# A change to a kernel

A Trainium2 kernel in raw Bass. Each change is traced through the code before it is run; then its result is given, and at the end why.

## The inputs

From the reference program:

~~~python
kernel_name = 'mk_lm_tower_d1_tok_ids512_r4_daef56'
~~~

The reference program's inputs, by name, type and shape:

~~~text
x: int32 [16, 256]
fside_BS_position: float32 [16, 256]
L0_tok_embeddings: float32 [3072, 128]
L0_tok_centers: float32 [3072]
L0_tok_log_variances: float32 [3072]
L0_attn_W_DQ: float32 [128, 64]
L0_attn_W_UQ: float32 [64, 256]
L0_attn_W_QR: float32 [64, 256]
L0_attn_W_DKV: float32 [128, 128]
L0_attn_W_UK: float32 [128, 64]
L0_attn_W_UV: float32 [128, 128]
L0_attn_W_KR: float32 [128, 64]
L0_attn_W_VR: float32 [128, 512]
L0_attn_W_O: float32 [512, 128]
L0_attn_q_ln_w: float32 [64]
L0_attn_kv_ln_w: float32 [128]
L0_attn_q_head_norm_w: float32 [64]
L0_attn_k_head_norm_w: float32 [64]
L0_ffn_w1: float32 [64, 128, 256]
L0_ffn_b1: float32 [64, 256]
L0_ffn_w2: float32 [64, 256, 128]
L0_ffn_b2: float32 [64, 128]
L0_ffn_router_w: float32 [128, 64]
L0_ffn_router_b: float32 [64]
~~~

## The kernel

This version passes the check below. Parts that the changes do not touch are left out, as marked.

~~~python
from contextlib import ExitStack
import numpy as np
import concourse.bass as bass
from concourse import mybir
F32 = mybir.dt.float32
F32R = mybir.dt.float32r
I32 = mybir.dt.int32
ACT = mybir.ActivationFunctionType
ALU = mybir.AluOpType
AX = mybir.AxisListType
P = 128
BATCH, SEQ, DIM = 16, 256, 128
TOKENS = BATCH * SEQ
TILES = TOKENS // P
# ... lines 15 to 18 left out
HEADS, KV, HD, DN, DR = 8, 2, 64, 32, 32
GROUP = HEADS // KV
# ... lines 21 to 45 left out
NH = HEADS + KV
def after(eng, sem, value):
    if not isinstance(value, int) or value > 0:
        eng.wait_ge(sem, value)
# ... lines 50 to 74 left out
def lm_tower(nc, tok, pos, emb, centers, logvar, w_dq, w_uq, w_qr, w_dkv, w_uk, w_uv, w_kr, w_vr, w_o,
# ... lines 76 to 79 left out
    with ExitStack() as whole:
        scattered = whole.enter_context(nc.semaphore("scattered"))
        rows_back = [whole.enter_context(nc.semaphore(f"rows_back{q}")) for q in range(TILES // QUAD)]
# ... lines 83 to 85 left out
        ident = keep("ident", [P, P])
# ... lines 87 to 90 left out
        with ExitStack() as attention:
            def part(name, shape, dt=F32):
                return attention.enter_context(nc.sbuf_tensor(name, shape, dt))
            w = {
                "latent": part("w_latent", [P, C_COLS]),
                "q": part("w_q", [P, GROUP, KV, HD]),
                "kv": part("w_kv", [P, KV * DN + KV * HD]),
                "out": part("w_out", [P, GROUP, DIM]),
                "q_in": part("wq_in", [P, GROUP, KV, HD]),
                "kv_in": part("wkv_in", [P, KV * DN + KV * HD]),
                "vr_in": part("vr_in", [P, GROUP, KV, HD]),
# ... lines 102 to 104 left out
                "k_scale": part("k_scale", [P, 1]),
# ... lines 106 to 108 left out
            causal = part("causal", [P, P])
# ... lines 110 to 113 left out
            stored = [attention.enter_context(nc.semaphore(f"mixed_stored{k}")) for k in range(HRING)]
            w_loaded = attention.enter_context(nc.semaphore("w_loaded"))
            with ExitStack() as tower:
                flag = tower.enter_context(nc.sbuf_tensor("flag", [1, 1], I32))
                e = embed_buffers(nc, tower)
                npos = tower.enter_context(nc.sbuf_tensor("npos", [P, TILES], F32))
                def load_weights(sp):
                    return load_attention(sp, w, w_loaded, w_dq, w_uq, w_qr, w_dkv, w_uk, w_uv, w_kr, w_vr, w_o,
                                          q_ln, kv_ln, q_hn, k_hn, rope_cos, rope_sin)
                spent, flag_of = embed_by_block(nc, tok, pos, centers, logvar, emb, e, ident, ones, ones_row, causal,
                                                npos, wsum, rsum, source, flag, by_slot, mixed, mixed_rows, stored,
                                                scattered, load_weights)
                embed_general(nc, e, h, ident, npos, wsum, rsum, source, mixed_rows, stored, flag_of, spent)
            with ExitStack() as mid:
                qk = mid.enter_context(nc.sbuf_tensor("qk", [P, TILES, NH, HD], F32))
                v_all = mid.enter_context(nc.sbuf_tensor("v_all", [P, TILES, KV * HD], F32))
                rms = mid.enter_context(nc.sbuf_tensor("rms", [P, TILES, NH], F32))
                qkn = mid.enter_context(nc.sbuf_tensor("qkn", [P, 2, NH, HD], F32))
                v_s = mid.enter_context(nc.sbuf_tensor("v_s", [P, 2, 2, KV * HD], F32))
                q_t = mid.enter_context(nc.sbuf_tensor("q_t", [P, 2, GROUP, P], F32))
                k_t = mid.enter_context(nc.sbuf_tensor("k_t", [P, 2, SEQ], F32))
                neg_max = mid.enter_context(nc.sbuf_tensor("neg_max", [P, 4, HEADS], F32))
                rowsum = mid.enter_context(nc.sbuf_tensor("rowsum", [P, 4, HEADS], F32))
# ... lines 137 to 146 stand in the diff
            x_lo = last.enter_context(nc.sbuf_tensor("x_lo", [P, TOKENS], F32R))
            comb_t = last.enter_context(nc.sbuf_tensor("comb_t", [EXPERTS, TOKENS], F32))
            f = expert_buffers(nc, last)
            loader = ExpertLoads(f, comb_rows, w1, b1, w2, b2_rev)
            route(nc, h, ident, ones_row, router_rev, router_b_rev, mv, rstd, x_hi, x_lo, comb_t, comb_rows, f, loader)
            experts(nc, h, ident, x_hi, x_lo, comb_t, f, loader, out)
def load_attention(sp, w, loaded, w_dq, w_uq, w_qr, w_dkv, w_uk, w_uv, w_kr, w_vr, w_o, q_ln, kv_ln, q_hn, k_hn,
                   rope_cos, rope_sin):
    def load(to, source):
        sp.dma_start(to, source).then_inc(loaded, 16)
        issued.append(to)
    issued = []
    half = DR // 2
    load(w["latent"][:, C_Q:C_KV], w_dq)
    load(w["latent"][:, C_KV:C_KR], w_dkv)
    load(w["latent"][:, C_KR:C_RES], w_kr)
    load(w["kv_in"][:, 0:KV * DN], w_uk)
    load(w["kv_in"][:, KV * DN:], w_uv)
    for lat in (slice(0, LQ), slice(LQ, 2 * LQ)):
        load(w["qln"][lat, :], q_ln.rearrange("(p a) -> p a", a=1))
    load(w["kvln"][:], kv_ln.rearrange("(p a) -> p a", a=1))
    for g in range(KV):
        heads_of = slice(g * GROUP, (g + 1) * GROUP)
        cols = slice(heads_of.start * DN, heads_of.stop * DN)
        wide = slice(heads_of.start * HD, heads_of.stop * HD)
        rows = slice(g * HD, (g + 1) * HD)
        load(w["vr_in"][:, :, g, :], w_vr[:, wide].rearrange("k (j d) -> k j d", d=HD))
        load(w["out"][rows, :, :], w_o[wide, :].rearrange("(j d) n -> d j n", d=HD))
        for lat in (slice(0, LQ), slice(LQ, 2 * LQ)):
            load(w["q_in"][lat, :, g, 0:DN], w_uq[:, cols].rearrange("k (j n) -> k j n", n=DN))
            load(w["q_in"][lat, :, g, DN:HD], w_qr[:, cols].rearrange("k (j n) -> k j n", n=DR))
# ... lines 178 to 184 left out
def embed_buffers(nc, ctx):
    def sb(name, shape):
        return ctx.enter_context(nc.sbuf_tensor(name, shape, F32))
# ... lines 188 to 192 left out
def embed_by_block(nc, tok, pos, centers, logvar, emb, e, ident, ones, ones_row, causal, npos, wsum, rsum, source, flag,
# ... lines 194 to 197 left out
    with ExitStack() as ctx:
        def sb(name, shape, dt=F32):
            return ctx.enter_context(nc.sbuf_tensor("b_" + name, shape, dt))
        def sem(name):
            handle = ctx.enter_context(nc.semaphore("b_" + name))
            numbers.append(handle.num)
            return handle
# ... lines 205 to 216 left out
        earlier = sb("earlier", [P, P])
# ... lines 218 to 230 left out
        square = sb("square", [P, 2, QUAD, P])
# ... lines 232 to 283 left out
        block = ctx.enter_context(nc.Block(name="by_block"))
# ... lines 285 to 287 left out
        @block.sync
# ... lines 289 to 314 left out
        @block.gpsimd
        def _(pool):
            pool.memset(ident[:], 0.0).then_inc(consts, 1)
# ... lines 318 to 326 left out
            pool.affine_select(out=ident[:], in_=ident[:], compare_op=ALU.not_equal, fill=1.0, base=0,
# ... lines 328 to 334 left out
            pool.affine_select(out=causal[:], in_=zeros[:], compare_op=ALU.is_ge, fill=MASKED, base=0,
# ... lines 336 to 343 left out
        @block.scalar
        def _(act):
            act.wait_ge(blocks_in, 32)
            act.activation(block_exp[:], blocks[:, 1, :], ACT.Exp, scale=-1.0).then_inc(block_expd, 1)
            def squares(q):
# ... lines 349 to 351 left out
                for k in range(QUAD):
                    t = q * QUAD + k
                    last = act.activation(square[:, q % 2, k, :], of_tile(q, k)[:, 0:P], ACT.Square,
# ... lines 355 to 365 left out
            for i in range(LOADS):
# ... lines 367 to 369 left out
                act.activation(gauss_t[:, i % 2], ps_g[:, i % 2, :], ACT.Copy).then_inc(copied, 1)
            load_flag(act, "act")
        @block.vector
        def _(dve):
# ... lines 374 to 422 left out
            for q in range(QUADS):
# ... lines 424 to 427 left out
                for k in (0, 2):
                    prec = ps_g[:, 2 * b + k // 2, :].rearrange("p (k a j) -> p k a j", k=2, a=2)[:, :, 1, :]
                    last = dve.tensor_tensor(z[:, b, k:k + 2, :], square[:, b, k:k + 2, :], prec, ALU.mult)
# ... lines 431 to 452 left out
            dve.tensor_tensor(edge_diag[:], ident[0:BLOCKS, 0:BLOCKS].unsqueeze(1).broadcast_to([BLOCKS, 3, BLOCKS]),
# ... lines 454 to 482 left out
        @block.tensor
        def _(pe):
            pe.wait_ge(masks, 3)
            pe.wait_ge(abs_ready, 1)
            pe.transpose(ps_a[:, 0:TILES], tok_f[:], ident[0:TILES, 0:TILES])
            pe.transpose(ps_a[:, TILES:2 * TILES], abs_rows[:], ident[0:TILES, 0:TILES]).then_inc(pos_turned, 1)
# ... lines 489 to 509 left out
            def turn(i):
# ... lines 511 to 513 left out
                for s in range(QUAD):
                    last = pe.transpose(ps_g[:, i % 2, s * P:(s + 1) * P], gauss_s[:, i * QUAD + s, :], ident[:])
# ... lines 516 to 533 left out
def embed_general(nc, e, h, ident, npos, wsum_out, rsum_out, source, mixed_rows, stored, flag_of, spent):
# ... lines 535 to 537 left out
    with ExitStack() as ctx:
        def sb(name, shape, dt=F32):
            return ctx.enter_context(nc.sbuf_tensor("g_" + name, shape, dt))
        def sem(name):
            return ctx.enter_context(nc.semaphore("g_" + name))
# ... lines 543 to 564 left out
        block = ctx.enter_context(nc.Block(name="g_embed"))
# ... lines 566 to 570 left out
        @block.scalar
        def _(act):
            def square(t, r):
                if in_range(t, TILES):
                    after(act, chosen, t - (RING - 1))
                    act.activation(z[:, r, :], cent[:], ACT.Square, bias=npos[:, bass.ds(t, 1)]).then_inc(squared, 1)
# ... lines 577 to 580 left out
            def copy_out(t, k):
                if in_range(t, TILES):
                    act.wait_ge(turned, t * PARTS + (k + 1))
                    after(act, product, (t - 1) * PARTS + (k + 1))
                    act.activation(gauss_t[:, k], ps_t[k][:], ACT.Copy).then_inc(copied, 1)
            def step(t, r):
                copy_out(t - 3, 0)
                square(t, r)
# ... lines 589 to 599 left out
        @block.gpsimd
# ... lines 601 to 610 left out
        @block.vector
# ... lines 612 to 645 left out
        @block.tensor
        def _(pe):
            def turn(t, r, k):
                if in_range(t, TILES):
                    pe.wait_ge(chosen, t + 1)
                    after(pe, copied, (t - 1) * PARTS + (k + 1))
                    for c in range(PC):
                        at = (k * PC + c) * P
                        last = pe.transpose(ps_t[k][:, c, :], gauss[:, r, at:at + P], ident[:])
                    last.then_inc(turned, 1)
            def multiply(t, b, k):
                if in_range(t, TILES):
                    if k == 0:
                        after(pe, tile_done, t - 1)
                    pe.wait_ge(copied, t * PARTS + (k + 1))
                    for c in range(PC):
                        last = pe.matmul(ps_h[:, b, 0:DIM], gauss_t[:, k, c, :], table[:, k * PC + c, :],
                                         start=(k == 0 and c == 0), stop=(k == PARTS - 1 and c == PC - 1))
                    last.then_inc(product, 1)
            def step(t, r):
                for k in range(PARTS):
                    turn(t, r, k)
                    multiply(t - 1, (r - 1) % 2, k)
            def body(pe):
                repeat(pe, step, TILES, RING)
# ... lines 671 to 677 stand in the diff
    half = DR // 2
    K_NOPE, V_AT = slice(0, KV * DN), slice(KV * DN, KV * (DN + HD))
    W_RES = slice(C_KR, C_COLS)
    RES_COLS = C_COLS - C_KR
    KR_AT, RES_AT = slice(0, KV * DR), slice(KV * DR, RES_COLS)
    KV_COLS = KV * (DN + HD)
    SS_KV, SS_Q = 2 * P, 2 * P + QUAD
    with ExitStack() as ctx:
        def sb(name, shape, dt=F32):
            return ctx.enter_context(nc.sbuf_tensor("p_" + name, shape, dt))
        def sem(name):
            return signals.enter_context(nc.semaphore("p_" + name))
        vr_t = sb("vr_t", [P, GROUP, DIM])
        eps_w = sb("eps_w", [P, TILES])
        stats = sb("stats", [P, QUAD, 6])
        mean_var = sb("mean_var", [P, 2, QUAD, 2])
        var_eps = sb("var_eps", [P, 2, QUAD])
        x_root = sb("x_root", [P, 2, QUAD])
        rstd = sb("rstd", [P, 2, QUAD])
        shift = sb("shift", [P, 2, QUAD])
        warm = sb("warm", [P, 1])
# ... lines 699 to 711 left out
        sq = sb("sq", [P, 4, NH, HD])
        hs = sb("hs", [P, 2, QUAD, NH])
        h_root = sb("h_root", [P, QUAD, NH])
        ps_xkv = ctx.enter_context(nc.psum_tensor("p_ps_xkv", [P, 512], F32))
        ps_cqs = ctx.enter_context(nc.psum_tensor("p_ps_cqs", [P, 512], F32))
        ps_rkv = ctx.enter_context(nc.psum_tensor("p_ps_rkv", [P, SLOTS_OF, 512], F32))
        ps_q = ctx.enter_context(nc.psum_tensor("p_ps_q", [P, SLOTS_OF, 512], F32))
        vr_turned = sem("vr_turned")
        vr_copied = sem("vr_copied")
        m_ready = sem("m_ready")
        w_ready = sem("w_ready")
        dve_step = sem("dve_step")
        var_ready = sem("var_ready")
        x_rooted = sem("x_rooted")
        ln_ready = sem("ln_ready")
        x_normed = sem("x_normed")
        x_turned = sem("x_turned")
        x_copied = sem("x_copied")
        c_ready = sem("c_ready")
        c_copied = sem("c_copied")
        ss_ready = sem("ss_ready")
        kv_mean_ready = sem("kv_mean_ready")
# ... lines 734 to 740 stand in the diff
        hs_ready = sem("hs_ready")
        h_rooted = sem("h_rooted")
        def tile_of(n):
            return n // QUAD * QUAD + ORDER[n % QUAD]
        def both(n):
            first = tile_of(n)
            return slice(first, first + 3, 2)
        def both_in_quad(n):
            return slice(ORDER[n % QUAD], ORDER[n % QUAD] + 3, 2)
        def square(act, n):
            if in_range(n, TILES):
                act.wait_ge(roped, n + 2)
                after(act, head_sums, n - 2)
                act.activation(sq[:, n % 4:n % 4 + 2], qk[:, both(n)], ACT.Square).then_inc(squared, 2)
        def root_heads(act, q):
            if in_range(q, QUADS):
                act.wait_ge(hs_ready, q + 1)
                act.activation(h_root[:], hs[:, q % 2], ACT.Sqrt).then_inc(h_rooted, 1)
        def sum_up(dve, n):
            if in_range(n, TILES):
                dve.wait_ge(squared, n + 2)
                dve.tensor_reduce(hs[:, n // QUAD % 2, both_in_quad(n), :], sq[:, n % 4:n % 4 + 2], AX.X, ALU.add
                                  ).then_inc(head_sums, 2)
        def head_means(dve, q):
            if in_range(q, QUADS):
                b = q % 2
                dve.wait_ge(head_sums, (q + 1) * QUAD)
                dve.scalar_tensor_tensor(out=hs[:, b, :, 0:HEADS], in0=hs[:, b, :, 0:HEADS], scalar=1.0 / HD,
                                         in1=eps_q[:, b].unsqueeze(2).broadcast_to([P, QUAD, HEADS]),
                                         op0=ALU.mult, op1=ALU.add)
                dve.tensor_scalar(hs[:, b, :, HEADS:NH], hs[:, b, :, HEADS:NH], 1.0 / HD, RMS_EPS, ALU.mult,
                                  ALU.add).then_inc(hs_ready, 1)
        def head_rms(dve, q):
            if in_range(q, QUADS):
                dve.wait_ge(h_rooted, q + 1)
                dve.reciprocal(rms[:, q * QUAD:(q + 1) * QUAD, :], h_root[:]).then_inc(rms_ready, 1)
        @block.gpsimd
# ... lines 778 to 784 left out
        @block.scalar
        def _(act):
            def root_x(q):
                if in_range(q, QUADS):
                    act.wait_ge(var_ready, q + 1)
                    act.activation(x_root[:, q % 2], var_eps[:, q % 2], ACT.Sqrt).then_inc(x_rooted, 1)
            def norm_x(q):
                if in_range(q, QUADS):
                    act.wait_ge(ln_ready, q + 1)
                    after(act, x_turned, q)
                    for k in range(QUAD):
                        last = act.activation(xn[:, k, :], h[:, q * QUAD + k, :], ACT.Identity,
                                              scale=rstd[:, q % 2, k:k + 1], bias=shift[:, q % 2, k:k + 1])
                    last.then_inc(x_normed, 1)
            def copy_x(q):
                if in_range(q, QUADS):
                    act.wait_ge(x_turned, q + 1)
                    act.activation(x_t[:, q % 2], ps_xkv[:], ACT.Copy).then_inc(x_copied, 1)
            def copy_c(q):
                if in_range(q, QUADS):
                    act.wait_ge(c_ready, q + 1)
                    after(act, ss_ready, q)
                    act.activation(ckv_sq[:], ps_xkv[:], ACT.Square)
                    act.activation(cq_sq[:], ps_cqs[:, 0:2 * P], ACT.Square)
                    act.activation(cq_t[:, q % 2], ps_cqs[:, 0:2 * P], ACT.Copy)
                    act.activation(ckv_t[:, q % 2], ps_xkv[:], ACT.Copy).then_inc(c_copied, 1)
            def root_kv(q):
                if in_range(q, QUADS):
                    act.wait_ge(kv_mean_ready, q + 1)
                    act.activation(kv_root[:], kv_mean[:], ACT.Sqrt).then_inc(kv_rooted, 1)
            def copy_tile(n):
                if in_range(n, TILES):
                    t, b, k = tile_of(n), n % SLOTS_OF, ORDER[n % QUAD]
                    rms_of = kv_rms[:, n // QUAD % 2, k:k + 1]
                    k_nope = ps_rkv[:, b, RES_COLS:RES_COLS + KV_COLS][:, K_NOPE].rearrange("p (n d) -> p n d", d=DN)
                    k_rope = ps_rkv[:, b, KR_AT].rearrange("p (n d) -> p n d", d=DR)
                    act.wait_ge(products, n + 1)
                    act.wait_ge(kv_ready, n // QUAD + 1)
                    act.activation(qk[:, t, 0:HEADS, :], ps_q[:, b, :].rearrange("p (n d) -> p n d", d=HD), ACT.Copy)
                    act.activation(qk[:, t, HEADS:NH, 0:DN], k_nope, ACT.Copy, scale=rms_of)
                    act.activation(qk[:, t, HEADS:NH, DN:HD], k_rope, ACT.Copy)
                    act.activation(v_all[:, t, :], ps_rkv[:, b, RES_COLS:RES_COLS + KV_COLS][:, V_AT], ACT.Copy,
                                   scale=rms_of).then_inc(tile_copied, 1)
            act.activation(warm[:], wsum[:, 0:1], ACT.Sqrt)
            root_x(0)
            norm_x(0)
            copy_x(0)
            root_x(1)
# ... lines 833 to 851 stand in the diff
            def statistics(q):
                if in_range(q, QUADS):
                    b, at = q % 2, slice(q * QUAD, (q + 1) * QUAD)
                    dve.wait_ge(rows_back[q], 16 * QUAD)
                    for k in range(QUAD):
                        last = dve.bn_stats(stats[:, k, :], h[:, q * QUAD + k, :])
                    link(last)
                    for k in range(QUAD):
                        last = dve.bn_aggr(mean_var[:, b, k, :], stats[:, k, :])
                    link(last)
                    dve.tensor_tensor(var_eps[:, b], mean_var[:, b, :, 1], eps_w[:, at], ALU.add
                                      ).then_inc(var_ready, 1)
            def deviations(q):
                if in_range(q, QUADS):
                    b = q % 2
                    dve.wait_ge(x_rooted, q + 1)
                    link(dve.reciprocal(rstd[:, b], x_root[:, b]))
                    dve.scalar_tensor_tensor(out=shift[:, b], in0=mean_var[:, b, :, 0], scalar=-1.0, in1=rstd[:, b],
                                             op0=ALU.mult, op1=ALU.mult).then_inc(ln_ready, 1)
            def latent_means(q):
                if in_range(q, QUADS):
                    after(dve, hs_ready, q - 1)
                    dve.wait_ge(ss_ready, q + 1)
                    dve.tensor_scalar(eps_q[:, q % 2], ps_cqs[:, SS_Q:SS_Q + QUAD], RMS_EPS / LQ, RMS_EPS * RMS_EPS,
                                      ALU.mult, ALU.add)
                    dve.tensor_scalar(kv_mean[:], ps_cqs[:, SS_KV:SS_KV + QUAD], 1.0 / LKV, RMS_EPS, ALU.mult, ALU.add
                                      ).then_inc(kv_mean_ready, 1)
            def latent_rms(q):
                if in_range(q, QUADS):
                    dve.wait_ge(kv_rooted, q + 1)
                    dve.reciprocal(kv_rms[:, q % 2], kv_root[:]).then_inc(kv_ready, 1)
# ... lines 883 to 889 stand in the diff
            def rotate(n):
                if in_range(n, TILES):
                    parity = tile_of(n) % 2
                    pair = qk[:, both(n)]
# ... lines 894 to 899 stand in the diff
                                      ALU.mult)
                    link(dve.tensor_tensor(turned_cos[:], pair[:, :, :, DN:HD], cos, ALU.mult))
                    dve.tensor_tensor(pair[:, :, :, DN:HD], turned_cos[:], turned_sin[:], ALU.add).then_inc(roped, 2)
            link(dve.scalar_tensor_tensor(out=eps_w[:], in0=wsum[:], scalar=LN_EPS, in1=wsum[:], op0=ALU.mult,
                                          op1=ALU.mult))
            for k in range(2):
                for g in range(2):
                    mark(dve.memset(halves[g * LQ:(g + 1) * LQ, k:k + 1], float(g == k)))
            dve.wait_ge(w_loaded, 16 * LOADS_OF_ATTENTION)
            dve.tensor_scalar(w["q"][:], w["q_in"][:], w["qln"][:, 0:1], None, ALU.mult)
            dve.tensor_scalar(w["kv"][:], w["kv_in"][:], w["kvln"][:, 0:1], None, ALU.mult)
            dve.scalar_tensor_tensor(out=w["k_scale"][:], in0=w["hn"][:, 0:1], scalar=float(HD) ** -0.5,
                                     in1=w["hn"][:, 1:2], op0=ALU.mult, op1=ALU.mult)
            dve.wait_ge(vr_turned, 1)
            dve.tensor_copy(vr_t[:].rearrange("p j d -> p (j d)"), ps_q[:, 0, :]).then_inc(vr_copied, 1)
            dve.wait_ge(m_ready, 1)
            dve.tensor_copy(w["latent"][:, C_RES:C_COLS], ps_rkv[:, 0, 0:DIM]).then_inc(w_ready, 1)
            statistics(0)
            deviations(0)
# ... lines 919 to 944 stand in the diff
            pe.wait_ge(w_loaded, 16 * LOADS_OF_ATTENTION)
            for j in range(GROUP):
                last = pe.transpose(ps_q[:, 0, j * P:(j + 1) * P], w["vr_in"][:, j].rearrange("k g d -> k (g d)"),
                                    ident[:])
            last.then_inc(vr_turned, 1)
            pe.wait_ge(vr_copied, 1)
            for j in range(GROUP):
                last = pe.matmul(ps_rkv[:, 0, 0:DIM], vr_t[:, j, :], w["out"][:, j, :], start=(j == 0),
                                 stop=(j == GROUP - 1))
            last.then_inc(m_ready, 1)
            def turn_x(q):
                if in_range(q, QUADS):
                    pe.wait_ge(x_normed, q + 1)
                    after(pe, c_copied, q)
                    for k in range(QUAD):
                        last = pe.transpose(ps_xkv[:, k * P:(k + 1) * P], xn[:, k, :], ident[:])
                    last.then_inc(x_turned, 1)
            def latents(q):
                if in_range(q, QUADS):
                    pe.wait_ge(x_copied, q + 1)
                    after(pe, kv_mean_ready, q)
                    for g in range(2):
                        pe.matmul(ps_cqs[g * LQ:(g + 1) * LQ, 0:2 * P], w["latent"][:, C_Q:C_KV],
                                  x_t[:, q % 2, g * 2 * P:(g + 1) * 2 * P], start=True, stop=True)
                    pe.matmul(ps_xkv[:], w["latent"][:, C_KV:C_KR], x_t[:, q % 2], start=True, stop=True
                              ).then_inc(c_ready, 1)
            def sums(q):
                if in_range(q, QUADS):
                    pe.wait_ge(c_copied, q + 1)
                    for k in range(QUAD):
                        pe.matmul(ps_cqs[:, SS_KV + k:SS_KV + k + 1], ckv_sq[:, k * P:(k + 1) * P], ones[:, 0:1], start=True, stop=True)
                    for k in range(2):
                        last = pe.matmul(ps_cqs[:, SS_Q + k:SS_Q + k + 3:2], cq_sq[:, k * P:(k + 1) * P], halves[:],
                                         start=True, stop=True)
                    last.then_inc(ss_ready, 1)
            def pair(n):
                if in_range(n, TILES):
                    b = n // QUAD % 2
# ... lines 983 to 988 stand in the diff
                        rows = slice(m * LQ, (m + 1) * LQ)
                        pe.matmul(ps_q[:, (n + m) % SLOTS_OF, :], cq_t[rows, b, k % 2 * P:(k % 2 + 1) * P],
                                  w["q"][rows].rearrange("k j g d -> k (j g d)"), start=True, stop=True)
                    for m in range(2):
                        k, slot = ORDER[(n + m) % QUAD], (n + m) % SLOTS_OF
                        at = slice(k * P, (k + 1) * P)
                        pe.matmul(ps_rkv[:, slot, 0:RES_COLS], x_t[:, b, at], w["latent"][:, W_RES], start=True,
                                  stop=True)
                        pe.matmul(ps_rkv[:, slot, RES_COLS:RES_COLS + KV_COLS], ckv_t[:, b, at], w["kv"][:],
                                  start=True, stop=True).then_inc(products, 1)
            turn_x(0)
            for s in range(QUADS + 1):
                first = (s - 1) * QUAD
                pair(first)
                latents(s)
                pair(first + 2)
                sums(s)
                turn_x(s + 1)
        def last_head_sums(dve):
            sum_up(dve, TILES - 2)
            head_means(dve, QUADS - 1)
        def last_head_roots(act):
            root_heads(act, QUADS - 1)
# ... lines 1012 to 1018 stand in the diff
    with ExitStack() as ctx:
        def sb(name, shape, dt=F32):
            return ctx.enter_context(nc.sbuf_tensor(name, shape, dt))
        def sem(name):
            return signals.enter_context(nc.semaphore(name))
        sm = sb("sm", [P, 4, HEADS, SEQ])
        p_t = sb("p_t", [P, 2, HEADS, P])
        o_t = sb("o_t", [P, GROUP, P])
        stats = sb("a_stats", [P, 6])
        mv_ring = sb("a_mv_ring", [P, 4, 2])
        warm = sb("a_warm", [P, 1])
        ps_qy = ctx.enter_context(nc.psum_tensor("ps_qy", [P, GROUP, P], F32))
        ps_ko = ctx.enter_context(nc.psum_tensor("ps_ko", [P, GROUP, P], F32))
        ps_s = ctx.enter_context(nc.psum_tensor("ps_s", [P, HEADS, SEQ], F32))
        ps_p = ctx.enter_context(nc.psum_tensor("ps_p", [P, HEADS, P], F32))
        qk_normed = sem("qk_normed")
        q_turned = sem("q_turned")
        k_turned = sem("k_turned")
        q_copied = sem("q_copied")
        k_copied = sem("k_copied")
        scored = sem("scored")
# ... lines 1040 to 1065 left out
        @block.scalar
        def _(act):
            def copy_k(u, r):
                if in_range(u, UNITS):
                    q, s = r % 2, r // 2 % 2
                    act.wait_ge(k_turned, u + 1)
                    act.activation(k_t[:, s, q * P:(q + 1) * P], ps_ko[:, 0, :], ACT.Copy, scale=k_scale[:, 0:1]
                                   ).then_inc(k_copied, 1)
            def copy_p(u, r, k):
                if in_range(u, UNITS):
                    act.wait_ge(p_turned, blocks_before(u, r) + k + 1)
                    act.activation(p_t[:, k], ps_p[:], ACT.Copy).then_inc(p_copied, 1)
            def exps(u, r, heads_of):
                if in_range(u, UNITS):
# ... lines 1080 to 1085 left out
                    if HEADS - 1 in heads_of:
                        last.then_inc(exp_done, 1)
            def copy_mv(u):
                if in_range(u, UNITS):
                    act.wait_ge(mv_ready, u + 4)
                    act.activation(mv[:, bass.ds(u, 4), :], mv_ring[:], ACT.Copy).then_inc(mv_copied, 1)
            def step(u, r):
# ... lines 1093 to 1096 left out
                exps(u - 2, (r - 2) % 4, range(FIRST_EXPS, HEADS))
# ... lines 1098 to 1106 left out
        @block.gpsimd
        def _(pool):
            def norm_qk(u, r):
                if in_range(u, UNITS):
                    after(pool, q_turned, u - 1)
                    pool.tensor_tensor(qkn[:, r % 2], qk[:, u], rms[:, bass.ds(u, 1), :]
                                       .rearrange("p a n -> p (a n)").unsqueeze(2).broadcast_to([P, NH, HD]),
                                       ALU.mult).then_inc(qk_normed, 1)
            def copy_v(u, r):
                if in_range(u, UNITS):
                    q, s = r % 2, r // 2 % 2
                    after(pool, mixed, u - 2 - q)
                    pool.tensor_copy(v_s[:, s, q, :], v_all[:, u, :]).then_inc(v_ready, 1)
            def norm_p(u, r):
                if in_range(u, UNITS):
                    keys = (r % 2 + 1) * P
                    pool.wait_ge(rinv_ready, u + 1)
                    pool.tensor_tensor(sm[:, r, :, 0:keys], sm[:, r, :, 0:keys],
                                       rinv[:, r, :].unsqueeze(2).broadcast_to([P, HEADS, keys]), ALU.mult
# ... lines 1126 to 1130 left out
            pool.wait_ge(rms_ready, 1)
# ... lines 1132 to 1134 left out
        @block.vector
        def _(dve):
            def copy_q(u, r):
                if in_range(u, UNITS):
                    dve.wait_ge(q_turned, u + 1)
                    dve.tensor_copy(q_t[:, r % 2], ps_qy[:]).then_inc(q_copied, 1)
# ... lines 1141 to 1152 left out
            def mask(u, r):
                if in_range(u, UNITS):
                    q = r % 2
                    dve.wait_ge(scored, u + 1)
                    if q:
                        after(dve, p_turned, blocks_before(u - 4, r) + q + 1)
                    dve.tensor_tensor(sm[:, r, :, q * P:(q + 1) * P], ps_s[:, :, q * P:(q + 1) * P],
                                      causal[:].unsqueeze(1).broadcast_to([P, HEADS, P]), ALU.add
# ... lines 1161 to 1170 left out
            def statistics(u, slot):
                if in_range(u, UNITS):
# ... lines 1173 to 1176 left out
                    if slot == 0:
                        after(dve, mv_copied, u // 4)
# ... lines 1179 to 1194 left out
        @block.tensor
        def _(pe):
            def project_out(u):
                if in_range(u, UNITS):
                    pe.wait_ge(o_copied, u + 1)
                    for j in range(GROUP):
                        last = pe.matmul(ps_qy[:, 0, :], o_t[:, j, :], w_out[:, j, :], start=(j == 0),
                                         stop=(j == GROUP - 1))
                    last.then_inc(y_ready, 1)
            def turn_p(u, r, k):
                if in_range(u, UNITS):
                    if k == 0:
                        pe.wait_ge(p_normed, u + 1)
                    after(pe, p_copied, blocks_before(u, r) + k)
                    for n in range(HEADS):
                        last = pe.transpose(ps_p[:, n, :], sm[:, r, n, k * P:(k + 1) * P], ident[:])
                    last.then_inc(p_turned, 1)
            def turn_q(u, r):
                if in_range(u, UNITS):
                    after(pe, y_added, u - 5)
                    after(pe, q_copied, u)
                    for j in range(GROUP):
                        last = pe.transpose(ps_qy[:, j, :], qkn[:, r % 2, KV * j:KV * (j + 1), :]
                                            .rearrange("p n d -> p (n d)"), ident[:])
                    last.then_inc(q_turned, 1)
            def turn_k(u, r):
                if in_range(u, UNITS):
                    pe.wait_ge(qk_normed, u + 1)
                    after(pe, o_copied, u - 5)
                    after(pe, k_copied, u)
                    pe.transpose(ps_ko[:, 0, :], qkn[:, r % 2, HEADS:NH, :].rearrange("p n d -> p (n d)"), ident[:]
                                 ).then_inc(k_turned, 1)
            def mix(u, r):
                if in_range(u, UNITS):
# ... lines 1229 to 1235 left out
                    for k in range(q + 1):
                        for g in range(KV):
                            at = slice(g * HD, (g + 1) * HD)
                            last = pe.matmul(ps_ko[at, :, :].rearrange("p j q -> p (j q)"), v_s[:, s, k, at],
# ... lines 1240 to 1242 left out
            def score(u, r):
                if in_range(u, UNITS):
                    q, s = r % 2, r // 2 % 2
                    pe.wait_ge(q_copied, u + 1)
                    pe.wait_ge(k_copied, u + 1)
                    after(pe, masked, u)
                    for n in (n for pair in range(GROUP) for n in (pair, pair + GROUP)):
                        at = slice(n // GROUP * HD, (n // GROUP + 1) * HD)
                        last = pe.matmul(ps_s[:, n, 0:(q + 1) * P], q_t[at, q, n % GROUP, :],
                                         k_t[at, s, 0:(q + 1) * P], start=True, stop=True)
                    last.then_inc(scored, 1)
            def step(u, r):
                v = u - 4
                turn_p(v, r, 0)
                turn_k(u + 1, (r + 1) % 4)
                score(u, r)
                if r % 2:
                    turn_p(v, r, 1)
                project_out(u - 5)
                mix(v, r)
                turn_q(u + 1, (r + 1) % 4)
# ... lines 1264 to 1269 stand in the diff
    QUADS = TILES // QT
    with ExitStack() as ctx:
        def sb(name, shape, dt=F32):
            return ctx.enter_context(nc.sbuf_tensor(name, shape, dt))
        def sem(name):
            return ctx.enter_context(nc.semaphore(name))
        rw = sb("rw", [P, EXPERTS])
        rb = sb("rb", [1, EXPERTS])
        shifted = sb("r_shifted", [P, TILES])
        root = sb("r_root", [P, TILES])
        shift = sb("r_shift", [P, TILES])
        warm = sb("r_warm", [P, 1])
        xn = sb("r_xn", [P, 2, QT, DIM])
        x_s = sb("x_s", [P, 2, GT])
        neg_max = sb("r_neg_max", [P, 2, QT])
        e1 = sb("e1", [P, 2, QT, EXPERTS])
        s1 = sb("s1", [P, 2, QT])
        neg_s1 = sb("neg_s1", [P, QT])
        neg_r1 = sb("neg_r1", [P, 2, QT])
        neg_p = sb("neg_p", [P, 2, QT, EXPERTS])
        e2 = sb("e2", [P, 2, QT, EXPERTS])
# ... lines 1291 to 1320 left out
        block = ctx.enter_context(nc.Block(name="route"))
# ... lines 1322 to 1325 left out
        @block.sync
# ... lines 1327 to 1342 left out
        @block.scalar
        def _(act):
            act.wait_ge(var_eps, 1)
            act.activation(root[:], shifted[:], ACT.Sqrt).then_inc(rooted, 1)
            def norm(q):
                if in_range(q, QUADS):
                    act.wait_ge(ln_ready, 1)
                    after(act, turned, q - 1)
# ... lines 1351 to 1355 left out
            def copy_x(q):
                if in_range(q, QUADS):
                    b = q % 2
                    act.wait_ge(turned, q + 1)
                    after(act, x_used, q - 1)
                    act.activation(x_s[:, b], ps_x[:, b], ACT.Copy).then_inc(x_copied, 1)
                    act.activation(x_hi[:, cols(q)], ps_x[:, b], ACT.Copy).then_inc(hi_ready, 1)
# ... lines 1363 to 1378 left out
            def weigh(q):
                if in_range(q, QUADS):
                    b = q % 2
                    act.wait_ge(r2_ready, q + 1)
                    after(act, comb_turned, q - 1)
                    for k in range(QT):
                        last = act.activation(comb[:, b, k, :], top[:, b, k, :], ACT.Copy, scale=r2[:, b, k:k + 1])
                    last.then_inc(comb_ready, 1)
            def copy_comb(q):
                if in_range(q, QUADS):
                    act.wait_ge(comb_turned, q + 1)
                    act.activation(comb_t[:, cols(q)], ps_c[0:EXPERTS, q % 2], ACT.Copy).then_inc(comb_copied, 1)
# ... lines 1391 to 1405 left out
        @block.gpsimd
# ... lines 1407 to 1413 left out
        @block.vector
        def _(dve):
# ... lines 1416 to 1465 left out
            for q in range(QUADS):
                maximum(q + 1)
                after(dve, comb_ready, q - 1)
                choose(q)
                probabilities(q + 1)
        @block.tensor
        def _(pe):
            pe.wait_ge(loads, 32)
            def turn_x(q):
                if in_range(q, QUADS):
                    pe.wait_ge(normed, q + 1)
                    after(pe, hi_ready, q - 1)
                    for k in range(QT):
                        last = pe.transpose(ps_x[:, q % 2, k * P:(k + 1) * P], xn[:, q % 2, k, :], ident[:])
                    last.then_inc(turned, 1)
            def logit(q):
                if in_range(q, QUADS):
                    b = q % 2
                    after(pe, exp_one, q - 1)
# ... lines 1485 to 1491 left out
            def turn_comb(q):
                if in_range(q, QUADS):
                    after(pe, comb_copied, q - 1)
                    pe.wait_ge(comb_ready, q + 1)
                    for k in range(QT):
                        last = pe.transpose(ps_c[0:EXPERTS, q % 2, k * P:(k + 1) * P], comb[:, q % 2, k, :], ident[:])
# ... lines 1498 to 1506 left out
def expert_buffers(nc, ctx):
    def sb(name, shape, dt=F32):
        return ctx.enter_context(nc.sbuf_tensor(name, shape, dt))
    def sem(name):
        return ctx.enter_context(nc.semaphore(name))
# ... lines 1512 to 1548 left out
def experts(nc, h, ident, x_hi, x_lo, comb_t, f, loader, out):
# ... lines 1550 to 1556 left out
    with ExitStack() as ctx:
        def sb(name, shape, dt=F32):
            return ctx.enter_context(nc.sbuf_tensor(name, shape, dt))
        def sem(name):
            return ctx.enter_context(nc.semaphore(name))
# ... lines 1562 to 1583 left out
        block = ctx.enter_context(nc.Block(name="experts"))
        y_tokens = out.rearrange("b s d -> (b s) d").rearrange("(w t p) d -> w p t d", w=SWEEPS, p=P)
        @block.sync
# ... lines 1587 to 1609 left out
        @block.gpsimd
# ... lines 1611 to 1620 left out
        @block.scalar
        def _(act):
# ... lines 1623 to 1628 left out
            def high(S, r, reuse):
# ... lines 1630 to 1632 left out
                act.activation(s_hi[:, r % RING], scaled[:, r % RING], ACT.Copy).then_inc(hi_ready, 1)
            act.activation(warm[:], ident[:, 0:1], ACT.Gelu)
            act.wait_ge(y_added, GROUPS)
            with act.Fori(0, SWEEPS) as w:
# ... lines 1637 to 1646 left out
                for g in range(GROUPS):
                    hold(act, summed, start + (STEPS - GROUPS + g + 1))
                    act.activation(y_t[:, g, :], ps_y[:, g, :], ACT.Copy).then_inc(y_copied, 1)
        @block.vector
# ... lines 1651 to 1686 left out
        @block.tensor
        def _(pe):
            pe.wait_ge(b1_in, 16)
            for c in range(HC):
                last = pe.transpose(ps_h[:, 0, 0, c * EXPERTS:(c + 1) * EXPERTS], b1_rows[:, c * P:(c + 1) * P],
                                    ident[0:EXPERTS, 0:EXPERTS])
# ... lines 1693 to 1696 left out
            def first(S, e, w, r, reuse):
# ... lines 1698 to 1719 left out
            with pe.Fori(0, SWEEPS) as w:
                start = w * STEPS
                for r in range(BODY):
# ... lines 1723 to 1726 left out
                    first(start + r, w * EXPERTS + r // GROUPS, w, r, r >= 2)
# ... lines 1728 to 1730 left out
                with pe.Fori(1, STEPS // BODY) as i:
                    for r in range(BODY):
                        at = start + i * BODY
                        second(at + (r - LAG), (r - LAG) % BODY, False)
                        first(at + r, w * EXPERTS + i * WRING + r // GROUPS, w, r, True)
                for r in range(LAG):
                    second(start + (STEPS - LAG + r), BODY - LAG + r, True)
                for g in range(GROUPS):
                    pe.wait_ge(y_copied, w * GROUPS + (g + 1))
                    for t in range(GTILES):
                        last = pe.transpose(ps_h[:, g // HC, g % HC, t * P:(t + 1) * P],
                                            y_t[:, g, t * P:(t + 1) * P], ident[:])
# ... lines 1743 to 1779 left out
~~~

## The check

Each version is built for the chip and then run in the instruction-level simulator with its race detector on. The run must end, and the outputs must be finite and agree with the reference within bounds. A version can fail by a data race, a semaphore race, a deadlock, NaN or inf, wrong values, a read of memory that it has not written, or a refusal by the build. The simulator fills memory that was never written with NaN and refuses most reads of bytes that still belong to an earlier tile.

## Change 1, to the kernel above

~~~diff
--- before.py
+++ after.py
@@ -137,10 +137,11 @@
                 rinv = mid.enter_context(nc.sbuf_tensor("rinv", [P, 4, HEADS], F32))
                 rms_ready = mid.enter_context(nc.semaphore("rms_ready"))
                 res_added = mid.enter_context(nc.semaphore("res_added"))
+                tile_copied = mid.enter_context(nc.semaphore("tile_copied"))
                 block = mid.enter_context(nc.Block(name="front_attend"))
                 last_heads = front(nc, block, mid, h, ident, ones, w, w_loaded, wsum, rsum, source, mixed_rows, stored, rows_back,
-                                   qk, v_all, rms, rms_ready, res_added)
-                attend(nc, block, mid, h, ident, causal, w["out"], w["k_scale"], qk, v_all, rms, rms_ready, res_added,
+                                   qk, v_all, rms, rms_ready, res_added, tile_copied)
+                attend(nc, block, mid, h, ident, causal, w["out"], w["k_scale"], qk, v_all, rms, rms_ready, res_added, tile_copied,
                        qkn, v_s, q_t, k_t, neg_max, rowsum, rinv, mv, *last_heads)
         with ExitStack() as last:
             x_hi = last.enter_context(nc.sbuf_tensor("x_hi", [P, TOKENS], F32R))
@@ -671,7 +672,7 @@
                 step(TILES, 0)
             engine_program(pe, "pe", body)
 def front(nc, block, signals, h, ident, ones, w, w_loaded, wsum, rsum, source, mixed_rows, stored, rows_back, qk, v_all,
-          rms, rms_ready, res_added):
+          rms, rms_ready, res_added, tile_copied):
     QUADS = TILES // QUAD
     ORDER = (0, 2, 1, 3)
     SLOTS_OF = 3
@@ -734,7 +735,6 @@
         kv_rooted = sem("kv_rooted")
         kv_ready = sem("kv_ready")
         products = sem("products")
-        tile_copied = sem("tile_copied")
         roped = sem("roped")
         squared = sem("squared")
         head_sums = sem("head_sums")
@@ -833,19 +833,18 @@
             norm_x(1)
             for s in range(QUADS + 1):
                 first = (s - 1) * QUAD
-                square(act, first - 2)
                 copy_tile(first)
                 copy_tile(first + 1)
+                copy_c(s)
                 root_heads(act, s - 2)
-                copy_c(s)
                 copy_tile(first + 2)
                 copy_tile(first + 3)
-                square(act, first)
+                root_x(s + 2)
                 copy_x(s + 1)
                 root_kv(s)
-                root_x(s + 2)
+                square(act, first)
                 norm_x(s + 2)
-            square(act, TILES - 2)
+                square(act, first + 2)
         @block.vector
         def _(dve):
             mark, settle, link = chain(dve, dve_step, 0)
@@ -883,7 +882,7 @@
             def residual(n):
                 if in_range(n, TILES):
                     t = tile_of(n)
-                    dve.wait_ge(tile_copied, n + 1)
+                    dve.wait_ge(products, n + 1)
                     dve.scalar_tensor_tensor(out=h[:, t, :], in0=h[:, t, :], scalar=rsum[:, t:t + 1],
                                              in1=ps_rkv[:, n % SLOTS_OF, RES_AT], op0=ALU.mult, op1=ALU.add
                                              ).then_inc(res_added, 1)
@@ -894,6 +893,7 @@
                     cos = w["cos"][:, parity:parity + 1, :].unsqueeze(1).broadcast_to([P, 2, NH, DR])
                     sin = w["sin"][:, parity:parity + 1, :].unsqueeze(1).broadcast_to([P, 2, NH, DR])
                     after(dve, roped, n)
+                    dve.wait_ge(tile_copied, n + 2)
                     dve.tensor_tensor(turned_sin[:, :, :, 0:half], pair[:, :, :, DN + half:HD], sin[:, :, :, 0:half],
                                       ALU.mult)
                     dve.tensor_tensor(turned_sin[:, :, :, half:DR], pair[:, :, :, DN:DN + half], sin[:, :, :, half:DR],
@@ -919,26 +919,25 @@
             statistics(1)
             deviations(1)
             latent_means(0)
-            latent_rms(0)
             statistics(2)
             deviations(2)
+            latent_rms(0)
             for s in range(1, QUADS + 1):
                 first = (s - 1) * QUAD
-                sum_up(dve, first - 4)
+                residual(first)
+                residual(first + 1)
                 sum_up(dve, first - 2)
                 head_means(dve, s - 2)
-                residual(first)
-                residual(first + 1)
                 rotate(first)
                 statistics(s + 2)
                 head_rms(dve, s - 2)
                 residual(first + 2)
                 residual(first + 3)
                 latent_means(s)
+                deviations(s + 2)
                 rotate(first + 2)
                 latent_rms(s)
-                deviations(s + 2)
-            sum_up(dve, TILES - 4)
+                sum_up(dve, first)
             settle()
         @block.tensor
         def _(pe):
@@ -983,6 +982,7 @@
                     if n == 0:
                         pe.wait_ge(w_ready, 1)
                     pe.wait_ge(c_copied, n // QUAD + 1)
+                    after(pe, tile_copied, n + 2 - SLOTS_OF)
                     after(pe, res_added, n + 2 - SLOTS_OF)
                     for m in range(2):
                         k = ORDER[(n + m) % QUAD]
@@ -1012,7 +1012,7 @@
         def last_head_rms(dve):
             head_rms(dve, QUADS - 1)
         return last_head_sums, last_head_roots, last_head_rms
-def attend(nc, block, signals, h, ident, causal, w_out, k_scale, qk, v_all, rms, rms_ready, res_added, qkn, v_s, q_t,
+def attend(nc, block, signals, h, ident, causal, w_out, k_scale, qk, v_all, rms, rms_ready, res_added, tile_copied, qkn, v_s, q_t,
            k_t, neg_max, rowsum, rinv, mv, last_head_sums, last_head_roots, last_head_rms):
     UNITS = 2 * BATCH
     FIRST_EXPS = 5
@@ -1264,6 +1264,7 @@
             turn_k(0, 0)
             turn_q(0, 0)
             pe.wait_ge(res_added, TILES)
+            pe.wait_ge(tile_copied, TILES)
             all_steps(pe, step)
 def route(nc, h, ident, ones_row, router_rev, router_b_rev, mv, rstd, x_hi, x_lo, comb_t, comb_rows, f, loader):
     QT = GT // P
~~~

### Trace

1. The hunks in order.
 - Caller: `tile_copied` is created in `mid` and passed to `front` and `attend`; its creation inside `front` goes.
 - ACT loop: `copy_c(s)` now precedes `root_heads`, `root_x(s + 2)` precedes `copy_x(s + 1)`, and the squares become `square(first)` and `square(first + 2)` in the same trip (`sq`, `squared`, `roped`).
 - `residual` waits on `products`, not `tile_copied` (`ps_rkv`, `h`).
 - `rotate` gains `dve.wait_ge(tile_copied, n + 2)` (`qk`).
 - DVE loop: new order of residuals, `sum_up`, `deviations`, `latent_rms`.
 - PE `pair` gains a wait on `tile_copied`.
 - `attend`, PE: extra wait `tile_copied >= TILES`.

2. The semaphore. `sem` in `front` entered its semaphores into `signals`, which is `mid`, so lifetime and count do not change. Only the last activation of `copy_tile` increments it, by 1 per tile, from ACT. All its waits are monotone `wait_ge` thresholds. Nothing clears it in the printed lines.

3. Slots of `ps_rkv` and `ps_q`, three each. `pair(n)` writes slots `n % 3` and `(n + 1) % 3`, last used by tiles n-3 and n-2. It therefore needs n-1 tiles finished; `n + 2 - SLOTS_OF` is n-1.
 - n=0 asks for nothing, n=2 for 1, n=4 for 3, n=30 for 29.
 - Formerly `res_added` implied `tile_copied`; now ACT's reads of both tensors and DVE's read of `ps_rkv` each have their own wait. Reuse is closed.

4. Does `residual` read ready data? `products` is incremented on the second `ps_rkv` matmul of each tile, and the residual-column matmul precedes it on PE, where the Trainium skill says matmuls complete in program order. `products >= n + 1` suffices for `RES_AT`.
 - It writes `h[:, t]`, which `norm_x` reads on ACT. `pair(n)` waits `c_copied >= n // QUAD + 1`, and that `copy_c` follows `norm_x` of the same quad through `x_normed`, `turn_x`, `copy_x` and `latents`. Closed.

5. Do two engines now read one bank together? After `products` reaches n+1, DVE reads `ps_rkv[:, n % 3, RES_AT]` and ACT's `copy_tile(n)` reads the same slot for k and v. Nothing orders the pair.
 - No bytes change: these are two reads, and the column ranges are disjoint (`RES_AT` against `KR_AT` and the KV columns).
 - The Trainium skill's PSUM page says two engines on one bank and quadrant collide, reads against reads included. ACT first copies 512 columns of `ps_q`, so DVE's 128-column read usually ends earlier; that is timing, not order.
 - As a memory race there is no writer. Whether the simulator counts read against read as a bank conflict cannot be told from the printed lines. This stays an open risk.

6. `rotate(n)` covers tiles `tile_of(n)` and that plus 2: n=0 gives 0 and 2, n=2 gives 1 and 3. Those are copies n and n+1, so `tile_copied >= n + 2` covers both before `pair` is read or written. `square(n)` waits `roped >= n + 2`, which follows.

7. Prologue, for a cycle.
 - ACT s=0: `copy_c(0)` needs `latents(0)`, which needs `copy_x(0)`, already issued. `root_x(2)` needs `var_ready >= 3`, from `statistics(2)`.
 - DVE reaches that after `latent_means(0)`, which needs `sums(0)`, which needs `copy_c(0)`.
 - `deviations(2)` needs `root_x(2)`; `latent_rms(0)` needs `root_kv(0)`, which ACT reaches after `copy_x(1)`, and that needs only `turn_x(1)`. `norm_x(2)` has `ln_ready` 3 by then. No cycle.

8. Trip s=1, first=0.
 - PE `pair(0)` gives products 2. DVE residuals 0 and 1 raise `res_added` to 2. ACT copies tiles 0 and 1 with `kv_ready` 1 from the prologue.
 - `rotate(0)` needs `tile_copied` 2. `pair(2)` needs both counters at 1. ACT copies 2 and 3. `root_x(3)` needs `statistics(3)`, after `rotate(0)`.
 - `copy_x(2)` needs `turn_x(2)`, behind `sums(1)`. `root_kv(1)` needs `latent_means(1)`, behind residuals 2 and 3.
 - `square(0)` needs roped 2. `deviations(3)` needs `root_x(3)`, earlier on ACT; `norm_x(3)` then runs. `square(2)` needs roped 4 from `rotate(2)`. `sum_up(0)` needs squared 2.

9. Trip s=2, first=4.
 - Residuals 4 and 5 need `pair(4)`: both counters at 3, true after s=1. `sum_up(2)` needs squared 4, from the end of ACT s=1.
 - `head_means(0)` needs `head_sums` 4, and has it. `root_heads(0)` follows `copy_c(2)`, which needs `latents(2)`: `kv_mean_ready` 2 and `x_copied` 3 both come from s=1. `head_rms(0)` then passes.
 - `pair(6)` needs counts of 5. `latent_means(2)` needs `hs_ready` 1, given by `head_means(0)`.
 No wait points to a later item on its own engine.

10. Trip s=8, first=28, with 32 tiles and eight quads. `pair(28)` needs 27 and `pair(30)` needs 29. `sum_up(26)` and `head_means(6)` run, then `sum_up(28)` at the end; `sum_up(30)` remains for `last_head_sums`, as named. `square(28)` and `square(30)` both run inside the loop. Out-of-range calls fall through.

11. Reused small buffers.
 - `sq`: `square(first)` waits `head_sums >= first - 2`, from `sum_up(first - 4)` at the end of the previous trip; `square(first + 2)` waits for `first`, from `sum_up(first - 2)` in this trip. For n=4 and 6 these are 2 and 4.
 - `hs`: `sum_up(first)` overwrites quad s-3, whose root was awaited by `head_rms(s - 3)` at trip s-1.
 - `rstd`, `shift`: `deviations(s + 2)` waits for `root_x(s + 2)`, after `norm_x(s)` on ACT.
 - `kv_rms`: `latent_rms(s)` waits for `root_kv(s)`, after the copies of trip s.
 - `kv_mean`: `latent_means(s)` follows `latent_rms(s - 1)`, which awaited the root.
 - `eps_q`: guarded by `hs_ready >= q - 1`.
 - `x_t`: `copy_x(s + 1)` waits for `turn_x(s + 1)`, behind both pairs on PE.
 All hold.

12. Entry to `attend`. Its PSUM tensors take over the banks `front` releases. The first turns precede the waits: if `ps_qy` and `ps_ko` fall on the `ps_xkv` and `ps_cqs` banks, the last readers are `copy_c(7)`, required by `pair(28)`, and `latent_means(7)`, before residual 28, required by `pair(30)` through `res_added` 29. Scores wait for both counters at 32. For the first quad, `v_all` and `qk` reach Pool through `rms_ready`, which follows squared, roped and `tile_copied`. The front-end tail order (last squares, then `sum_up(28)`) is as before.

13. Weighing. Every dependency that `residual` carried through `tile_copied` has an explicit replacement in `rotate`, `pair` and `attend`, and the reordered loops have no cycle. The riskiest new access is DVE's read of `ps_rkv` beside ACT's read of the same bank; as a byte race it closes because neither writes, and reuse closes on `after(pe, tile_copied, n + 2 - SLOTS_OF)` together with `after(pe, res_added, n + 2 - SLOTS_OF)`. Forecast: it passes, with a bank conflict as the remaining risk.

Verdict before the run: it passes the check (chance of passing: 75 in 100).

### Result

The version failed with a data race.

~~~text
PsumBankConflict: PSUM bank conflict (core 0): Activation READ(p_ps_rkv) and the earlier DVE READ(p_ps_rkv) both use PSUM bank 2, partitions 0-31, and nothing orders them: the earlier instruction is DVE instruction #248 and engine Activation is only synchronized with DVE instructions through #247.
Prior Instruction I-2516 : DVE TensorScalarPtr wait:S[p_products]>=1 out=[dt.float32@h_set:[[4096, 128], [1, 128]]] in=[dt.float32@h_set:[[4096, 128], [1, 128]], dt.float32@rsum_set:[[32, 128], [1, 1]], dt.float32@p_ps_rkv_set+64:[[1536, 128], [1, 128]]] op0=AluOpType.mult reverse0=False op1=AluOpType.add reverse1=False apply_transpose=False is_tensor_scalar_addr=False is_scalar_tensor_tensor=True is_tensor_tensor_scan=False negate_second_output=False  update:S[res_added]++1
Current Instruction I-2089 : ACT Activation out=[dt.float32@qk_set+512:[[20480, 128], [64, 2], [1, 32]]] in=[dt.float32@p_ps_rkv_set+192:[[1536, 128], [1, 64]], 0, dt.float32@p_kv_rms_set:[[8, 128], [1, 1]], 0] func=ActivationFunctionType.Copy 
~~~

## Trying a fix

Step 5 already names this pair as an open risk. DVE #248 is `residual(0)`, shown by its wait `p_products>=1`; I-2089 is `copy_tile(0)`'s `k_nope` read, offset 192, same bank 2. A repair must order the two reads; making ACT wait on `res_added` leaves `residual` waiting on `products` alone.

~~~diff
--- before.py
+++ after.py
@@ -822,4 +822,5 @@
                     act.wait_ge(kv_ready, n // QUAD + 1)
                     act.activation(qk[:, t, 0:HEADS, :], ps_q[:, b, :].rearrange("p (n d) -> p n d", d=HD), ACT.Copy)
+                    act.wait_ge(res_added, n + 1)
                     act.activation(qk[:, t, HEADS:NH, 0:DN], k_nope, ACT.Copy, scale=rms_of)
                     act.activation(qk[:, t, HEADS:NH, DN:HD], k_rope, ACT.Copy)
~~~

Residual n completes before ACT touches slot `n % 3` of `ps_rkv`, and `pair` already guards reuse of the slot. The new risk is a cycle: `residual(first + 2)` stands behind `rotate(first)` and `head_rms(s - 2)`, but those need only the first two copies and `root_heads(s - 2)`, all ahead of `copy_tile(first + 2)` on ACT. `res_added` rises only on DVE, so the count is exact. A fault hidden in the reordered loops weighs more. Chance of passing: 88 in 100.

The patched version passed the check.

The run confirms that the reads of `ps_rkv` are now ordered and that the added wait deadlocks nothing under the simulator; the patched version was not run on a chip. The patch cures the fault and keeps the early `residual`. It gives up ACT's chance to read a slot before or beside DVE. PE's `res_added` wait in `pair` is now implied by `tile_copied`.

## Why change 1 failed

The deciding rule is that two engines reading one PSUM bank and partition group need an order between them. The message states it, and the Trainium skill's PSUM page says the same, reads against reads included. In the passing kernel `dve.wait_ge(tile_copied, n + 1)` put DVE's read after ACT's.

On a chip an overlap raises `PSUM_COLLISION` and can return wrong data, by that page. Whether these two overlap in time is not run.

The trace in hindsight. Step 5 found the exact pair and wrote "Nothing orders the pair", then left it as "an open risk" because "Whether the simulator counts read against read as a bank conflict cannot be told". The check as printed names a data race and does not mention bank conflicts, so its text alone left that open. But the PSUM page cited in that step counts reads against reads and asks for a guard by bank and quadrant, so an unordered pair should have weighed against a pass.

Step 13 kept the bank conflict only as a remaining risk and closed the access with "as a byte race it closes because neither writes". That tests bytes where the rule goes by bank and quadrant. Its claim that every dependency had a replacement is false: the old wait ordered ACT's slot reads before DVE's, and none of `rotate`, `pair` or `attend` restores that. The patched version orders them the other way round, inside `copy_tile`.

Step 4 closed data readiness, which is true but not this question. The timing argument in step 5, that DVE's read usually ends before ACT reaches the slot, rightly was not taken as an order. The slot count n-1 in step 3 holds, and so do the loop trips in steps 7 to 10.

To carry over. When a wait between two engines that access one PSUM bank and quadrant is replaced by a wait on their common producer, check that the two accesses are still ordered with each other, even at disjoint columns with no writer.
